# A change to a kernel

A Trainium2 kernel in Tile. Each change is traced through the code before it is run; then its result is given, and at the end why.

## The inputs

From the reference program:

~~~python
kernel_name = 'mk_seq_preln_d2_jaxref_r8_5db1d4'
~~~

The reference program's inputs, by name, type and shape:

~~~text
L0_attn_x: float32 [4, 512, 256]
L0_attn_Wq: float32 [256, 256]
L0_attn_bq: float32 [256]
L0_attn_Wkv: float32 [32, 256]
L0_attn_bkv: float32 [32]
L0_ffn_gate_w: float32 [2, 256]
L0_ffn_w_gate: float32 [2, 1024, 256]
L0_ffn_w_up: float32 [2, 1024, 256]
L0_ffn_w_down: float32 [2, 256, 1024]
L1_attn_W_xproj: float32 [48, 256]
L1_attn_W_dt: float32 [256, 32]
L1_attn_b_dt: float32 [256]
L1_attn_A_log: float32 [256, 8]
L1_attn_D_param: float32 [256]
L1_ffn_gate_w: float32 [64, 256]
L1_ffn_w_gate: float32 [64, 256, 176]
L1_ffn_w_up: float32 [64, 256, 176]
L1_ffn_w_down: float32 [64, 176, 256]
L1_ffn_sh_gate: float32 [352, 256]
L1_ffn_sh_up: float32 [352, 256]
L1_ffn_sh_down: float32 [256, 352]
~~~

## The kernel

This version passes the check below. Parts that the changes do not touch are left out, as marked.

~~~python
from contextlib import ExitStack, contextmanager
import concourse.bass as bass
import concourse.tile as tile
from concourse import mybir
from concourse._compat import with_exitstack
from concourse.masks import make_identity, make_upper_triangular
F32 = mybir.dt.float32
I32 = mybir.dt.int32
U32 = mybir.dt.uint32
BF16 = mybir.dt.bfloat16
AF = mybir.ActivationFunctionType
ALU = mybir.AluOpType
AX = mybir.AxisListType
P = 128
NB, L, D = 4, 512, 256
NJ = L // P
T = NB * L
H, HD = 16, 16
QKV = H * HD + 2 * HD
E0, FF = 2, 1024
NF = FF // P
NT0 = NJ + E0 - 1
NEAR = (2, 0, 0, 0)
RW0 = D + 2
NOBODY = 4096
NS, DTR = 8, 32
NBC = 2 * NS
NX = 2 * DTR
E1, F1, TOPK, CAP = 64, 176, 6, 64
FH = F1 // 2
FSH = 2 * F1
SH_CHUNKS = [(0, 128), (128, 128), (256, 96)]
XR = D + E1
TURNS = 30
EARLY = 24
AHEAD = 5
BEGUN = 1
PART = NB - 1
T2 = 2 * L
TP = PART * L
TL = T - T2
LEAD = 6
EPS = 1e-5
TINY = 2.0**-126
def _together(*gens):
    gens = [(g, n) for g, n in gens if n]
    done = [0] * len(gens)
    while any(d < n for d, (_, n) in zip(done, gens)):
        i = min(range(len(gens)), key=lambda k: (done[k] + 1) / gens[k][1] if done[k] < gens[k][1] else 9e9)
        gens[i][0][done[i]]()
        done[i] += 1
def _all(steps):
    try:
        while True:
            next(steps)
    except StopIteration as end:
        return end.value
def _each(steps):
    return lambda: next(steps, None)
@contextmanager
def _in_turn(tc):
    order = mybir.DependencyInfo(mybir.DependencyClass.NoSync, mybir.DependencyReason.DATA)
    traced = tc.nc.cur_bb.bb.instructions
    first = len(traced)
    yield
    last = {}
    for i in traced[first:]:
        if i.engine == mybir.EngineType.SP:
            continue
        if i.engine in last:
            tc.add_manual_dep(i, last[i.engine], order, reason="in turn")
        last[i.engine] = i.name
# ... lines 73 to 98 left out
):
    nc = tc.nc
    x_rows = x_in.rearrange("b (j p) d -> b p j d", p=P)
    const = ctx.enter_context(tc.tile_pool(name="const", bufs=1))
    keep = ctx.enter_context(tc.tile_pool(name="keep", bufs=1))
    dram = ctx.enter_context(tc.tile_pool(name="dram", bufs=1, space=bass.MemoryType.DRAM))
    xrow = dram.tile([T, XR], F32, name="xrow")
    ytabs = [dram.tile([2 * TP + P, D], F32, name=f"ytab{i}") for i in range(2)]
    ylast = dram.tile([2 * TL + P, D], F32, name="ylast")
    by_expert = [dram.tile([NT0 * P, RW0], F32, name=f"by_expert{b}") for b in range(NB)]
    back = [dram.tile([L, D], F32, name=f"back{b}") for b in range(NB)]
    xs = [keep.tile([P, NJ, D], F32, name=f"x{b}") for b in range(NB)]
    for b in range(2):
        nc.sync.dma_start(xs[b], x_rows[b])
    wqkv = const.tile([P, 2, QKV], F32, name="wqkv")
    nc.scalar.dma_start(wqkv[:, :, 0 : H * HD], wq_t.rearrange("(c p) o -> p c o", p=P))
    nc.scalar.dma_start(wqkv[:, :, H * HD : QKV], wkv_t.rearrange("(c p) o -> p c o", p=P))
    bias = const.tile([P, QKV], F32, name="bias")
    nc.scalar.dma_start(bias[:, 0 : H * HD], bq.partition_broadcast(P))
    nc.scalar.dma_start(bias[:, H * HD : QKV], bkv.partition_broadcast(P))
    gate0 = const.tile([P, 2, E0], F32, name="gate0")
    gate1 = const.tile([P, 2, E1], F32, name="gate1")
    wx = const.tile([P, 2, NX], F32, name="wx")
    wdt = const.tile([NX, D], F32, name="wdt")
    bdt = const.tile([P, 2], F32, name="bdt")
    dpar = const.tile([P, 2], F32, name="dpar")
    aneg = const.tile([P, 2, NS], F32, name="aneg")
    shg = const.tile([P, 2, FSH], F32, name="shg")
    shu = const.tile([P, 2, FSH], F32, name="shu")
    shd = const.tile([P, 3, D], F32, name="shd")
    ident = const.tile([P, P], F32, name="ident")
    make_identity(nc, ident)
    tri = const.tile([P, P], F32, name="tri")
    make_upper_triangular(nc, tri, 1.0, diag=False)
    all_ones = const.tile([P, P], F32, name="all_ones")
    nc.vector.memset(all_ones, 1.0)
    blank = const.tile([P, RW0], F32, name="blank")
    nc.vector.memset(blank, 0.0)
    nc.vector.memset(blank[:, D + 1 : RW0].bitcast(U32), NOBODY)
    token_i = const.tile([P, NJ], I32, name="token_i")
    nc.gpsimd.iota(token_i, pattern=[[P, NJ]], base=0, channel_multiplier=1)
    token = const.tile([P, NJ], F32, name="token")
    nc.vector.tensor_copy(token, token_i)
    tile_i = const.tile([P, NT0], I32, name="tile_i")
    nc.gpsimd.iota(tile_i, pattern=[[1, NT0]], base=0, channel_multiplier=0)
    tile_no = const.tile([P, NT0], F32, name="tile_no")
    nc.vector.tensor_copy(tile_no, tile_i)
    tile_at = const.tile([P, NJ], F32, name="tile_at")
    nc.vector.tensor_scalar_mul(tile_at, tile_no[:, 0:NJ], float(P))
    NK = 96
    nc.gpsimd.memset(wx[:, :, NBC:DTR], 0.0)
    sel = const.tile([NK, NBC, P], BF16, name="sel")
# ... lines 151 to 154 left out
    parts = const.tile([NK, L], BF16, name="parts")
    nc.gpsimd.memset(parts, 0.0)
    ones = const.tile([P, 1], F32, name="ones")
    nc.vector.memset(ones, 1.0)
    ends = const.tile([P, 2], F32, name="ends")
    nc.vector.memset(ends[:, 0:1], -1.0)
    nc.vector.memset(ends[:, 1:2], -2.0)
    eps = const.tile([P, 1], F32, name="eps")
    nc.vector.memset(eps, EPS)
    zero_row = blank[:, 0:D]
    rank = const.tile([P, L], F32, name="rank")
    behind_of = const.tile([P, 3], F32, name="behind_of")
# ... lines 167 to 169 left out
    iota_p = const.tile([P, 1], I32, name="iota_p")
    nc.gpsimd.iota(iota_p, pattern=[[0, 1]], base=0, channel_multiplier=1)
    odd = const.tile([P, 2], F32, name="odd")
    nc.vector.memset(odd, 0.0)
    spare = const.tile([P, 2], F32, name="spare")
# ... lines 175 to 177 left out
    lists01 = keep.tile([64, 2, CAP], F32, name="lists01")
    lists = keep.tile([64, 5, CAP], F32, name="lists")
    perm = keep.tile([64, E1], F32, name="perm")
    order = keep.tile([1, E1], I32, name="order")
    early = keep.tile([64, 1], F32, name="early")
    scores_t = keep.tile([64, 2, L], F32, name="scores_t")
    earlier = const.tile([64, E1], F32, name="earlier")
    same = const.tile([64, E1], F32, name="same")
# ... lines 186 to 198 left out
    second_of = const.tile([64, 1], F32, name="second_of")
# ... lines 200 to 202 left out
    number = const.tile([64, 1], F32, name="number")
    nc.vector.tensor_copy(number, iota_p[0:64, :])
    whole = const.tile([64, 2], F32, name="whole")
    nc.vector.memset(whole, 0.5)
    behind_done = const.tile([P, E1 // 2], F32, name="behind_done")
    nc.vector.memset(behind_done[:, 0:EARLY], float(T2))
    nc.vector.memset(behind_done[:, EARLY:], float(TP))
    masks = keep.tile([P, NJ, 2, E1], F32, name="masks")
    slot_tok = [keep.tile([P, E1 // 2], U32, name=f"slot_tok{i}") for i in range(3)]
    slot_row = [keep.tile([P, E1 // 2], U32, name=f"slot_row{i}") for i in range(3)]
    def moe_weights(g, pool):
        wgu = pool.tile([P, 2, 2, 2, F1], F32, tag="wgu", name=f"wgu{g}")
        wd = pool.tile([FH, 2, 2, D], F32, tag="wd", name=f"wd{g}")
        with tc.issue_after(chain["weights"].ins) if chain.get("weights") else ExitStack():
            e = nc.sync.value_load(order[0:1, 2 * g : 2 * g + 1], min_val=0, max_val=E1 - 2)
        pair = bass.ds(e, 2)
        nc.sync.dma_start(wgu[:, :, 0, :, :], wg1[pair].rearrange("e (p c) f -> p e c f", c=2))
        nc.sync.dma_start(wgu[:, :, 1, :, :], wu1[pair].rearrange("e (p c) f -> p e c f", c=2))
        chain["weights"] = nc.sync.dma_start(wd, wd1[pair].rearrange("e (p c) h -> p e c h", c=2))
        return wgu, wd
    with ExitStack() as st:
        first = st.enter_context(ExitStack())
        w0 = first.enter_context(tc.tile_pool(name="w0", bufs=1, side="right"))
        wk = st.enter_context(tc.tile_pool(name="wk", bufs=1))
        sm = st.enter_context(tc.tile_pool(name="sm", bufs=2))
        ps = st.enter_context(tc.tile_pool(name="ps", bufs=1, space=bass.MemoryType.PSUM))
        nc.scalar.dma_start(gate0, gate0_t.rearrange("(c p) e -> p c e", p=P))
        nc.scalar.dma_start(aneg, a_log.rearrange("(c p) n -> p c n", p=P))
        wg0 = w0.tile([P, E0, 2, FF], F32, name="wg0")
        wu0 = w0.tile([P, E0, 2, FF], F32, name="wu0")
        wd0 = w0.tile([P, E0, NF, D], F32, name="wd0")
# ... lines 234 to 243 left out
        rank_i = wk.tile([P, L], I32, tag="run", name="rank_i")
# ... lines 245 to 261 left out
        def layernorm(x, xn, name, tag="xnt", bufs=2, bank="tp"):
            stats = sm.tile([P, NJ, 6], F32, tag="stats", name=f"stats_{name}")
            mv = sm.tile([P, NJ, 2], F32, tag="mv", name=f"mv_{name}")
# ... lines 265 to 267 left out
            rstd = sm.tile([P, NJ], F32, tag="rstd", name=f"rstd_{name}")
# ... lines 269 to 275 left out
            xnt = wk.tile([P, 2, L], F32, tag=tag, name=f"xnt_{name}", bufs=bufs)
            for c in range(2):
                tp = ps.tile([P, L], F32, tag=bank, bufs=2, name=f"tp_{name}_{c}")
# ... lines 279 to 282 left out
        def zeros(i):
            with tc.issue_after(chain["fetch"].ins):
                for ytab in ytabs:
                    nc.sync.dma_start(ytab[i * P : (i + 1) * P, :], zero_row)
        stores, chain = {}, {}
        DATA = mybir.DependencyInfo(mybir.DependencyClass.Sync, mybir.DependencyReason.DATA)
        def apart(key, store):
            for other in stores.setdefault(key, []):
                tc.declare_no_dep(store.ins, other.ins, reason="the rows differ")
            stores[key].append(store)
        def behind(key, load):
            for store in stores[key]:
                tc.add_manual_dep(load.ins, store.ins.name, DATA, reason="reads the rows")
        def first_layer(b):
            x = xs[b]
            s = {}
            def attention():
                bank = "bc" if b else "tp"
                xn = wk.tile([P, NJ, D], F32, tag=("acc", "du", "delta")[b % 3], name=f"xna{b}")
                xnt = _all(layernorm(x, xn, f"a{b}", bank=bank))
                qkv = wk.tile([P, NJ, QKV], F32, tag="row", name=f"qkv{b}", bufs=3)
                for j in range(NJ):
                    pq = ps.tile([P, 512], F32, tag=bank, bufs=2, name=f"pq{b}_{j}")
# ... lines 306 to 314 left out
                prod = wk.tile(four, F32, tag="da", name=f"prod{b}", bufs=2)
                nc.vector.tensor_tensor(prod, q, k, ALU.mult)
                sc = sm.tile([P, NJ, H], F32, tag="sc", name=f"sc{b}")
                nc.vector.tensor_reduce(sc, prod, AX.X, ALU.add)
                nc.vector.tensor_scalar_mul(sc, sc, 1.0 / HD**0.5)
                ex = sm.tile([P, NJ, H], F32, tag="ex", name=f"ex{b}")
                nc.vector.tensor_tensor(ex, sc, sc, ALU.subtract)
                nc.scalar.activation(ex, ex, AF.Exp)
                rec = sm.tile([P, NJ, H], F32, tag="rec", name=f"rec{b}")
# ... lines 324 to 327 left out
            def gate():
                rows = wk.tile([P, NJ, RW0], F32, tag="row", name=f"xnf{b}", bufs=3)
                xnt = _all(layernorm(x, rows, f"f{b}"))
                pl = ps.tile([P, NJ, E0], F32, tag="tp", bufs=2, name=f"pl{b}")
# ... lines 332 to 337 left out
                pr = sm.tile(two, F32, tag="pr", name=f"pr{b}")
                nc.vector.tensor_copy(pr, pl)
                mx = sm.tile([P, NJ], F32, tag="mx", name=f"mx{b}")
# ... lines 341 to 346 left out
                m0 = sm.tile([P, NJ], F32, tag="m0", name=f"m0_{b}")
# ... lines 348 to 350 left out
                pp = ps.tile([P, 2, NJ], F32, tag="tp", bufs=2, name=f"pp{b}")
                nc.tensor.matmul(pp[:, 0, :], tri, m0, start=True, stop=True)
                nc.tensor.matmul(pp[:, 1, :], all_ones, m0, start=True, stop=True)
                upto = sm.tile([P, NJ], F32, tag="upto", name=f"upto{b}")
                nc.vector.tensor_tensor_scan(upto, all_ones[:, 0:NJ], pp[:, 1, :], 0.0, ALU.mult, ALU.add)
                before = sm.tile([P, NJ], F32, tag="before", name=f"before{b}")
                nc.vector.tensor_tensor(before, upto, pp[:, 1, :], ALU.subtract)
                nc.vector.tensor_tensor(before, before, pp[:, 0, :], ALU.add)
                begun = sm.tile([P, NJ], F32, tag="begun", name=f"begun{b}")
                tiles0 = sm.tile([P, 1], F32, tag="tiles0", name=f"tiles0_{b}")
                nc.vector.tensor_scalar(begun, tile_at, upto[:, NJ - 1 : NJ], None, ALU.is_lt, ALU.add, accum_out=tiles0)
                of1 = s["of1"] = keep.tile([1, NT0], I32, name=f"of1_{b}")
                nc.vector.tensor_scalar(of1, tile_no[0:1, :], tiles0[0:1, :], None, ALU.is_ge)
                rows0 = sm.tile([P, 1], F32, tag="rows0", name=f"rows0_{b}")
                nc.vector.tensor_scalar_mul(rows0, tiles0, float(P))
                other = sm.tile([P, NJ], F32, tag="other", name=f"other{b}")
# ... lines 367 to 369 left out
                if NEAR[b]:
# ... lines 371 to 373 left out
                    fills = s["fills"] = wk.tile(four, F32, tag="w", name=f"fills{b}", bufs=3)
# ... lines 375 to 381 left out
                    about = s["about"] = sm.tile([P, NJ, 2], F32, tag="about", name=f"about{b}", bufs=1)
                    nc.vector.tensor_copy(about[:, :, 0], rows[:, :, D])
                    nc.vector.tensor_scalar_add(about[:, :, 1], token, -float(NOBODY))
                at = sm.tile([P, NJ], U32, tag="at", name=f"at{b}")
# ... lines 386 to 401 left out
            def fetch(i):
                if i < NEAR[b]:
                    return
                xe = s["xe", i] = w0.tile([P, RW0], F32, tag="xe", name=f"xe{b}_{i}", bufs=5)
                chain["fetch"] = nc.sync.dma_start(xe, by_expert[b][bass.ts(i, P), :])
                behind(("by_expert", b), chain["fetch"])
            def turn(i):
                tp = ps.tile([P, 2, P], F32, tag="tp", bufs=2, name=f"tpe{b}_{i}")
# ... lines 410 to 422 left out
                xet = s["xet", i] = w0.tile([P, 2, P], F32, tag="xet", name=f"xet{b}_{i}", bufs=2)
# ... lines 424 to 429 left out
                pa = ps.tile([P, 2], F32, tag="tp", bufs=2, name=f"pa{b}_{i}")
# ... lines 431 to 434 left out
                prob = s["prob", i] = sm.tile([P, 1], F32, tag="prob", name=f"prob{b}_{i}")
                nc.vector.tensor_copy(prob, pa[:, 0:1])
                to = s["to", i] = sm.tile([P, 1], U32, tag="to0", name=f"to{b}_{i}")
                nc.vector.tensor_scalar_add(to, pa[:, 1:2], float(NOBODY))
            def hidden(i, f):
                pair = []
                cols = slice(f * L, (f + 1) * L)
                for w, n in ((wg0, "g"), (wu0, "u")):
                    t = ps.tile([P, L], F32, tag="gu", name=f"p{n}{b}_{i}_{f}", bufs=3)
# ... lines 444 to 447 left out
                sg = wk.tile([P, L], F32, tag="sg", name=f"sg{b}_{i}_{f}", bufs=2)
                nc.scalar.activation(sg, pair[0], AF.Silu)
                h = s["h", i, f] = w0.tile([P, L], F32, tag="h", name=f"h{b}_{i}_{f}", bufs=3)
                nc.vector.tensor_tensor(h, sg, pair[1], ALU.mult)
            def turned(i, f):
                th = ps.tile([P, NF // 2, P], F32, tag="tp", bufs=2, name=f"th{b}_{i}_{f}")
                for k in range(NF // 2):
                    nc.tensor.transpose(th[:, k, :], s["h", i, f][:, bass.ts(k, P)], ident)
                ht = s["ht", i, f] = w0.tile([P, NF // 2, P], F32, tag="ht", name=f"ht{b}_{i}_{f}", bufs=3)
                nc.scalar.copy(ht, th)
            def down(i, f):
                if f == 0:
                    s["po", i] = ps.tile([P, D], F32, tag="o", name=f"po{b}_{i}")
# ... lines 461 to 472 left out
                yo = w0.tile([P, D], F32, tag="yo", name=f"yo{b}_{i}", bufs=2)
# ... lines 474 to 485 left out
            def join():
                y = wk.tile([P, NJ, D], F32, tag="row", name=f"back{b}", bufs=3)
                load = nc.sync.dma_start(y, back[b].rearrange("(j p) d -> p j d", p=P))
                behind(("back", b), load)
                nc.vector.tensor_tensor(x, x, y, ALU.add)
            tiles = [(fetch, turn, hidden, turned, down, i) for i in range(NT0)]
            return attention, gate, tiles, join
        def gated_experts(tiles, joins):
            halves = [(t, f) for t in tiles for f in range(2)]
            def step(n):
                if n == 0:
                    for fetch, *_, i in tiles[0:3]:
                        fetch(i)
                    _, turn, *_, i = tiles[0]
                    turn(i)
                if n < len(halves):
                    (_, _, hidden, _, _, i), f = halves[n]
                    hidden(i, f)
                    if f == 0 and n // 2 + 3 < len(tiles):
                        fetch, *_, j = tiles[n // 2 + 3]
                        fetch(j)
                if 0 <= n - 1 < len(halves):
                    (*_, turned, _, i), f = halves[n - 1]
                    turned(i, f)
                if n < len(halves) and n % 2 == 0 and n // 2 + 1 < len(tiles):
                    _, turn, *_, j = tiles[n // 2 + 1]
                    turn(j)
                if 0 <= n - 2 < len(halves):
                    (*_, down, i), f = halves[n - 2]
                    down(i, f)
                    if (n - 1) % (2 * NT0) == 0 and n <= PART * 2 * NT0 + 1:
                        joins[(n - 1) // (2 * NT0) - 1]()
            return [lambda n=n: step(n) for n in range(len(halves) + 2)]
        chain = {}
        def greatest(best, v):
            for i in range(0, CAP, 8):
                nc.vector.max(best[:, i : i + 8], v)
                if i + 8 < CAP:
                    nc.vector.match_replace(v, best[:, i : i + 8], v, 0.0)
                if i % 16:
                    yield
        def second_layer(b):
            x = xs[b]
            s = {}
            def scan_inputs():
                xn = wk.tile([P, NJ, D], F32, tag="row", name=f"xns{b}", bufs=3)
                xnt = s["xnt"] = yield from layernorm(x, xn, f"s{b}")
                yield
                px = ps.tile([NX, L], F32, tag="tp", bufs=2, name=f"px{b}")
                for c in range(2):
                    nc.tensor.matmul(px, wx[:, c, :], xnt[:, c, :], start=(c == 0), stop=(c == 1))
                xd = wk.tile([NX, L], F32, tag="xd", name=f"xd{b}")
                nc.scalar.copy(xd[DTR:NX, :], px[DTR:NX, :])
                part = parts
                nc.scalar.copy(part[0:NBC, :], px[0:NBC, :])
                left = wk.tile([NBC, L], F32, tag="left", name=f"left{b}")
                nc.vector.tensor_tensor(left, px[0:NBC, :], part[0:NBC, :], ALU.subtract)
                mid = wk.tile([NBC, L], BF16, tag="mid", name=f"mid{b}")
                nc.vector.tensor_copy(mid, left)
                nc.vector.tensor_tensor(part[64 : 64 + NBC, :], left, mid, ALU.subtract)
                nc.scalar.copy(part[32 : 32 + NBC, :], mid)
                yield
                both = [P, 2, L]
                pos = wk.tile(both, F32, tag="w", name=f"sp_p{b}", bufs=3)
                ex = wk.tile(both, F32, tag="w", name=f"sp_e{b}", bufs=3)
                pds = []
                for c in range(2):
                    pd = ps.tile([P, L], F32, tag="bc", name=f"pd{b}_{c}", bufs=2)
                    pds.append(pd)
                    nc.tensor.matmul(pd, wdt[DTR:NX, bass.ts(c, P)], xd[DTR:NX, :], start=True, stop=True)
                    nc.scalar.activation(ex[:, c, :], pd, AF.Abs, bias=bdt[:, c : c + 1])
                nc.scalar.activation(ex, ex, AF.Exp, scale=-1.0)
# ... lines 558 to 560 left out
                u = wk.tile(both, F32, tag="da", name=f"sp_u{b}", bufs=2)
# ... lines 562 to 566 left out
                delta = s["delta"] = wk.tile(both, F32, tag="delta", name=f"delta{b}")
                nc.vector.tensor_tensor(delta, u, pos, ALU.add)
                du = s["du"] = wk.tile(both, F32, tag="du", name=f"du{b}")
                nc.vector.tensor_tensor(du, delta, xnt, ALU.mult)
            both = [P, 2, L]
            def row_copies(n, k):
                t = ps.tile([P, L], F32, tag="bc", name=f"bc{b}_{n}_{k}", bufs=2)
                nc.tensor.matmul(t, sel[:, k * NS + n, :], parts, start=True, stop=True)
                s["bc", k] = t.unsqueeze(1).to_broadcast(both)
            def decay(n):
                da = s["da", n] = wk.tile(both, F32, tag="da", name=f"da{b}_{n}", bufs=2)
                for c in range(2):
                    nc.scalar.activation(da[:, c, :], s["delta"][:, c, :], AF.Exp, scale=aneg[:, c, n : n + 1])
            def moved(n):
                w = s["w"] = wk.tile(both, F32, tag="w", name=f"w{b}_{n}", bufs=3)
                nc.vector.tensor_tensor(w, s["du"], s["bc", 0], ALU.mult)
            def scanned(n, c):
                da, w = s["da", n], s["w"]
                nc.vector.tensor_tensor_scan(w[:, c, :], da[:, c, :], w[:, c, :], 0.0, ALU.mult, ALU.add)
            def added(n):
                w = s["w"]
                if n == 0:
                    acc = s["acc"] = wk.tile(both, F32, tag="acc", name=f"acc{b}")
                    nc.vector.tensor_tensor(acc, w, s["bc", 1], ALU.mult)
                    for c in range(2):
                        nc.vector.scalar_tensor_tensor(
                            acc[:, c, :], s["xnt"][:, c, :], dpar[:, c : c + 1], acc[:, c, :], ALU.mult, ALU.add
                        )
                else:
                    nc.vector.tensor_tensor(w, w, s["bc", 1], ALU.mult)
                    if n == NS - 1:
                        s["last"] = w
                    elif b < PART - 1:
                        nc.gpsimd.dma_start(s["acc"], w, accum_op=ALU.add)
                    else:
                        nc.vector.tensor_tensor(s["acc"], s["acc"], w, ALU.add)
            def state(n):
                row_copies(n, 0)
                row_copies(n, 1)
                moved(n)
                decay(n)
                scanned(n, 0)
                scanned(n, 1)
                added(n)
# ... lines 611 to 625 left out
            def scan_out():
                acc = s["acc"]
                for i in range(NJ // 2):
                    half = (slice(None), slice(None), bass.ts(i, 2 * P))
                    nc.vector.tensor_tensor(acc[half], acc[half], s["last"][half], ALU.add)
                tps = []
                for i in range(NJ // 2):
                    tp = ps.tile([P, 2, D], F32, tag="tp", bufs=2, name=f"tpy{b}_{i}")
                    tps.append(tp)
                    for j in range(2):
                        for c in range(2):
                            nc.tensor.transpose(tp[:, j, bass.ts(c, P)], acc[:, c, bass.ts(2 * i + j, P)], ident)
                yield
                for i in range(NJ // 2):
                    nc.vector.tensor_tensor(x[:, 2 * i : 2 * i + 2, :], x[:, 2 * i : 2 * i + 2, :], tps[i], ALU.add)
            def scores():
                xr = s["xr"] = wk.tile([P, NJ, XR + 2], F32, tag="row", name=f"xr{b}", bufs=3)
                nc.vector.tensor_copy(xr[:, :, XR : XR + 2], ends.unsqueeze(1).to_broadcast([P, NJ, 2]))
                xnt = s["xnt3"] = yield from layernorm(x, xr, f"r{b}", "xnt3", 3)
                yield
                pl = ps.tile([P, NJ, E1], F32, tag="tp", bufs=2, name=f"pl1_{b}")
                for j in range(NJ):
                    for c in range(2):
                        nc.tensor.matmul(
                            pl[:, j, :], xnt[:, c, bass.ts(j, P)], gate1[:, c, :], start=(c == 0), stop=(c == 1)
                        )
                all_e = [P, NJ, E1]
                mx = sm.tile([P, NJ], F32, tag="mx", name=f"mx1_{b}")
                nc.vector.tensor_reduce(mx, pl, AX.X, ALU.max)
                lg = sm.tile(all_e, F32, tag="lg", name=f"lg{b}", bufs=1)
# ... lines 656 to 660 left out
                nc.vector.tensor_tensor(lg, lg, mx.unsqueeze(2).to_broadcast(all_e), ALU.mult)
                nc.vector.scalar_tensor_tensor(xr[:, :, D:XR], lg, TINY, lg, ALU.is_ge, ALU.mult)
                if b < PART:
                    keep_rows()
            rows_to = xrow[b * L : (b + 1) * L, :].rearrange("(j p) c -> p j c", p=P)
            def keep_rows():
                nc.sync.dma_start(rows_to[:, :, 0:D], s["xr"][:, :, 0:D])
            def turn_scores():
                tp = ps.tile([E1, L], F32, tag="tp", bufs=2, name=f"tps{b}")
                for j in range(NJ):
                    nc.tensor.transpose(tp[:, bass.ts(j, P)], s["xr"][:, j, D:XR], ident)
                nc.scalar.copy(scores_t[:, b % 2, :], tp)
            def keep_scores():
                pp = ps.tile([P, NJ, E1], F32, tag="tp", bufs=2, name=f"psc{b}")
                for j in range(NJ):
                    nc.tensor.matmul(pp[:, j, :], scores_t[:, b % 2, bass.ts(j, P)], perm, start=True, stop=True)
                sc = sm.tile([P, NJ, E1], F32, tag="ordered", name=f"ordered{b}", bufs=1)
                nc.scalar.copy(sc, pp)
                nc.sync.dma_start(rows_to[:, :, D:XR], sc)
            def choose():
                xr = s["xr"]
                if b == 0:
                    chain["mask"] = masks
                elif b > 1:
                    chain["mask"] = masks[:, 2 * (b % 2) : 2 * (b % 2) + 2, :, :]
                mask = chain["mask"]
                m8 = sm.tile([P, NJ, 8], F32, tag="m8", name=f"m8_{b}")
                rest = sm.tile([P, NJ, E1 + 2], F32, tag="rest", name=f"rest{b}", bufs=1)
                for j in range(NJ):
                    nc.vector.max(m8[:, j, :], xr[:, j, D:XR])
                nc.vector.tensor_copy(m8[:, :, TOPK:8], ends.unsqueeze(1).to_broadcast([P, NJ, 2]))
                for j in range(NJ):
                    nc.vector.match_replace(rest[:, j, :], m8[:, j, :], xr[:, j, D : XR + 2], -3.0)
                if b < 2:
                    nc.vector.tensor_scalar(mask[:, :, b, :], rest[:, :, 0:E1], -3.0, None, ALU.is_equal)
                else:
                    for h in range(2):
                        part = rest[:, 2 * h : 2 * h + 2, 0:E1]
                        nc.vector.tensor_scalar(mask[:, :, h, :], part, -3.0, None, ALU.is_equal)
                if b < PART:
                    turn_scores()
            def ranked(to):
                mask = chain["mask"]
                n = mask.shape[1]
                tp = ps.tile([P, n * P], F32, tag="tp", bufs=2, name=f"tpm{b}")
                for j in range(n):
                    nc.tensor.transpose(tp[:, bass.ts(j, P)], mask[:, j, :, :].rearrange("p k e -> p (k e)"), ident)
                v = wk.tile([P, L], F32, tag="run", name=f"rank{b}")[:, 0 : n * P]
                nc.vector.scalar_tensor_tensor(
                    v, rank[:, 0 : n * P], behind_of[:, b - 1 : b], tp, ALU.subtract, ALU.mult
                )
                best = sm.tile([P, CAP], F32, tag="best", name=f"best{b}", bufs=1)
                yield
                yield from greatest(best, v)
                for h in range(2):
                    nc.vector.tensor_copy(to[:, h, :], best[64 * h : 64 * h + 64, :])
            def shared(i):
                f0, fn = SH_CHUNKS[i]
                pair = []
                for w, n in ((shg, "g"), (shu, "u")):
                    t = ps.tile([P, L], F32, tag="gu", name=f"ps{n}{b}_{i}", bufs=3)
                    for c in range(2):
                        nc.tensor.matmul(
                            t[0:fn, :], w[:, c, f0 : f0 + fn], s["xnt3"][:, c, :], start=(c == 0), stop=(c == 1)
                        )
                    pair.append(t)
                sg = wk.tile([P, L], F32, tag="sg", name=f"ssg{b}_{i}", bufs=2)
                nc.scalar.activation(sg[0:fn, :], pair[0][0:fn, :], AF.Silu)
                h = mo.tile([P, L], F32, tag="sh", name=f"sh{b}_{i}", bufs=3)
                nc.vector.tensor_tensor(h[0:fn, :], sg[0:fn, :], pair[1][0:fn, :], ALU.mult)
                s["h", i] = h
            def shared_down():
                bank = {"tag": "gu", "bufs": 3} if b < PART else {"tag": "bc", "bufs": 2}
                for j in range(NJ):
                    po = ps.tile([P, D], F32, name=f"pso{b}_{j}", **bank)
                    for i, (_, fn) in enumerate(SH_CHUNKS):
                        nc.tensor.matmul(
                            po, s["h", i][0:fn, bass.ts(j, P)], shd[0:fn, i, :], start=(i == 0), stop=(i == 2)
                        )
                    nc.vector.tensor_tensor(x[:, j, :], x[:, j, :], po, ALU.add)
            states = [lambda n=n: state(n) for n in range(NS)]
            to = (None, lists01, lists[:, 1:3, :], lists[:, 3:5, :])[b]
            routing = [scores, lambda: (choose() for _ in range(1)), lambda: ranked(to)]
            more = [keep_scores] if b < PART else [keep_rows, turn_scores, keep_scores]
            shared_steps = [lambda i=i: shared(i) for i in range(3)] + [shared_down]
            return scan_inputs, states, states_in_turn, scan_out, routing, more, shared_steps
        def slots(i):
            n = (2, 3, 5)[i]
            v = wk.tile([P, L], F32, tag="run", name=f"merge{i}")[0:64, 0 : n * CAP]
            nc.vector.tensor_copy(v, (lists if i else lists01)[:, 0:n, :].rearrange("e n s -> e (n s)"))
            best = lists[:, 0, :] if i == 0 else sm.tile([64, CAP], F32, tag="slots", name=f"slots{i}", bufs=1)
            yield from greatest(best, v)
            chain["slots", i] = best
            if i == 0:
                in_order(best)
            tpt = ps.tile([CAP, E1], F32, tag="tp", bufs=2, name=f"tpt{i}")
            nc.tensor.matmul(tpt, best, perm, start=True, stop=True)
            by_pair = tpt.rearrange("s (g e) -> s e g", e=2)
            raw = sm.tile([P, E1 // 2], F32, tag="raw", name=f"raw{i}", bufs=1)
            for e in range(2):
                nc.vector.tensor_scalar(raw[64 * e : 64 * e + 64, :], by_pair[:, e, :], -1.0, float(T), ALU.mult, ALU.add)
            nc.vector.tensor_scalar_min(slot_tok[i], raw, float((T2, TP, T)[i] - 1))
            full = sm.tile([P, E1 // 2], F32, tag="full", name=f"full{i}")
            nc.vector.tensor_scalar(full, raw, float(T), None, ALU.is_lt)
            to = sm.tile([P, E1 // 2], F32, tag="to", name=f"to{i}")
            k = i // 2
            if k:
                new = sm.tile([P, E1 // 2], F32, tag="new", name="is_new")
                nc.vector.tensor_tensor(new, raw, behind_done, ALU.is_ge)
                nc.vector.tensor_tensor(full, full, new, ALU.mult)
                nc.vector.tensor_scalar(to, raw, float(T2), 0.0, ALU.subtract, ALU.max)
                nc.vector.tensor_scalar(to, to, odd[:, k : k + 1], spare[:, k : k + 1], ALU.add, ALU.subtract)
            else:
                nc.vector.tensor_scalar(to, raw, odd[:, k : k + 1], spare[:, k : k + 1], ALU.add, ALU.subtract)
            nc.vector.tensor_tensor(to, to, full, ALU.mult)
            nc.vector.tensor_scalar(slot_row[i], to, spare[:, k : k + 1], None, ALU.add)
        def in_order(best):
            full = sm.tile([64, 1], F32, tag="o_full", name="o_full", bufs=1)
            nc.vector.tensor_scalar(full, best[:, CAP - 1 : CAP], 0.0, None, ALU.is_gt)
            both = ps.tile([64, 1], F32, tag="tp", bufs=2, name="o_both")
            nc.tensor.matmul(both, same, full, start=True, stop=True)
            nc.vector.tensor_scalar(whole[:, 0:1], both, 2.0, 0.5, ALU.is_ge, ALU.mult)
            po = ps.tile([64, 3], F32, tag="tp", bufs=2, name="o_sums")
            nc.tensor.matmul(po[:, 0:2], earlier, whole, start=True, stop=True)
            nc.tensor.matmul(po[:, 2:3], all_ones[0:64, 0:64], whole[:, 0:1], start=True, stop=True)
            sums = sm.tile([64, 3], F32, tag="o_in", name="o_in", bufs=1)
            nc.vector.tensor_copy(sums, po)
            at = sm.tile([64, 4], F32, tag="o_at", name="o_at", bufs=1)
# ... lines 789 to 796 left out
            nc.vector.tensor_scalar(at[:, 3:4], at[:, 3:4], -1.0, float(T), ALU.mult, ALU.add)
            nc.vector.tensor_scalar(perm, rank[0:64, 0:E1], at[:, 3:4], None, ALU.is_equal)
            pn = ps.tile([1, E1], F32, tag="tp", bufs=2, name="o_numbers")
            nc.tensor.matmul(pn, number, perm, start=True, stop=True)
            chain["weights"] = chain["fetch"]
            nc.vector.tensor_copy(order, pn)
        NG = E1 // 2
        def routed(i, sums):
            s = {}
            def kind(g):
                return 2 if i else int(g >= EARLY)
            def gather(g):
                k = kind(g)
                n = (T2, TP, T)[k]
                assert ("slots", k) in chain
                xg = s["xg", g] = mo.tile([P, XR], F32, tag="xg", name=f"xg{i}_{g}", bufs=6)
                nc.gpsimd.indirect_dma_start(
                    out=xg,
                    out_offset=None,
                    in_=xrow[0:n, :],
                    in_offset=bass.IndirectOffsetOnAxis(ap=slot_tok[k][:, g : g + 1], axis=0),
                    bounds_check=n - 1,
                    oob_is_err=False,
                )
            def tokens(g):
                tp = ps.tile([P, 2, P], F32, tag="tp", bufs=2, name=f"mtp{i}_{g}")
                by_row = s["xg", g][:, 0:D].rearrange("s (p c) -> s c p", c=2)
                for c in range(2):
                    nc.tensor.transpose(tp[:, c, :], by_row[:, c, :], ident)
                xt = s["xt", g] = mo.tile([P, 2, P], F32, tag="xt", name=f"xt{i}_{g}")
                nc.scalar.copy(xt, tp)
            def up(g):
                wgu, _ = ahead[i, g]
                xt = s["xt", g]
                gu = ps.tile([P, 2, F1], F32, tag="gu", name=f"mgu{i}_{g}", bufs=3)
                for e in range(2):
                    rows = slice(e * CAP, (e + 1) * CAP)
                    for c in range(2):
                        nc.tensor.matmul(
                            gu[rows, :, :], xt[:, c, rows], wgu[:, e, :, c, :], start=(c == 0), stop=(c == 1)
                        )
                sg = mo.tile([P, F1], F32, tag="sg", name=f"msg{i}_{g}")
                nc.scalar.activation(sg, gu[:, 0, :], AF.Silu)
                s["gu", g] = sg, gu
            def multiply(g):
                sg, gu = s["gu", g]
                h = s["h", g] = mo.tile([P, F1], F32, tag="h", name=f"mh{i}_{g}")
                nc.vector.tensor_tensor(h, sg, gu[:, 1, :], ALU.mult)
            def turn(g):
                th = ps.tile([FH, 2, P], F32, tag="tp", bufs=2, name=f"mth{i}_{g}")
                by_row = s["h", g].rearrange("s (p c) -> s c p", c=2)
                for c in range(2):
                    nc.tensor.transpose(th[:, c, :], by_row[:, c, :], ident)
                ht = s["ht", g] = mo.tile([FH, 2, P], F32, tag="ht", name=f"mht{i}_{g}")
                nc.scalar.copy(ht, th)
            def down(g):
                _, wd = ahead[i, g]
                ht, xg = s["ht", g], s["xg", g]
                po = ps.tile([P, D], F32, tag="o", name=f"mpo{i}_{g}")
                for e in range(2):
                    rows = slice(e * CAP, (e + 1) * CAP)
                    for c in range(2):
                        nc.tensor.matmul(po[rows, :], ht[:, c, rows], wd[:, e, c, :], start=(c == 0), stop=(c == 1))
                dw = mo.tile([P, D], F32, tag="dw", name=f"mdw{i}_{g}", bufs=4)
                for e in range(2):
                    rows = slice(e * CAP, (e + 1) * CAP)
                    score = xg[rows, D + 2 * g + e : D + 2 * g + e + 1]
                    if e == 0:
                        nc.scalar.activation(dw[rows, :], po[rows, :], AF.Copy, scale=score)
                    else:
                        chain["scaled"] = nc.vector.tensor_scalar_mul(dw[rows, :], po[rows, :], score)
                nc.gpsimd.indirect_dma_start(
                    out=sums(g)[:, :],
                    out_offset=bass.IndirectOffsetOnAxis(ap=slot_row[kind(g)][:, g : g + 1], axis=0),
                    in_=dw,
                    in_offset=None,
                    bounds_check=2 * (TL if i else TP) + P - 1,
                    oob_is_err=True,
                    compute_op=ALU.add,
                )
            return gather, tokens, up, multiply, turn, down
        def by_token(tab, half, b):
            r0 = half * (tab.shape[0] - P) // 2 + b * L
            return tab[r0 : r0 + L, :].rearrange("(j p) d -> p j d", p=P)
        attend, gates, tiles, joins = zip(*(first_layer(b) for b in range(NB)))
        attend[0]()
        gates[0]()
        later_loads()
        experts = gated_experts([t for ts in tiles for t in ts], joins)
        halves = 2 * NT0
        attend[1]()
        experts.pop(0)()
        for step in experts[0:2]:
            step()
        gates[1]()
        others = [f for b in range(2, NB) for f in (attend[b], gates[b])]
        _together((experts[2 : halves - 1], halves - 3), (others, len(others)))
        experts.insert(0, None)
        for step in experts[halves : halves + LEAD]:
            step()
        zero = [lambda i=i: zeros(i) for i in range((2 * TP + P) // P)]
        layers = [second_layer(b) for b in range(NB)]
        shared, scored, routing = [], [], []
        _all(layers[0][0]())
        for b in range(PART):
            _, states, _, scan_out, next_routing, keep_scores, next_shared = layers[b]
            part = experts[(b + 1) * halves + LEAD : (b + 2) * halves + LEAD]
            shared, scored = shared + next_shared, scored + keep_scores
            if b == PART - 1:
                break
            scan = [states[0]]
            for n in range(1, NS):
                scan += [lambda n=n: _all(routing[n // 2]())] * (n % 2 and n // 2 < len(routing)) + [states[n]]
            _together((scan, len(scan)), (part, len(part)), (zero, len(zero)))
            routing, zero = next_routing[: 2 + b], []
            _all(layers[b + 1][0]())
            _all(scan_out())
        scan = [lambda f=f: _all(f()) for f in routing[0:2]] + [states[0], lambda: _all(routing[2]())]
        _together((scan, len(scan)), (part, len(part)))
        _all(slots(0))
        for step in scored[0:2]:
            step()
        first.close()
        mw0 = ctx.enter_context(tc.tile_pool(name="mw0", bufs=AHEAD, side="right", reuse_waits="tile"))
        mo = ctx.enter_context(tc.tile_pool(name="mo", bufs=2, side="right", reuse_waits="tile"))
        ahead = {(0, g): moe_weights(g, mw0) for g in range(AHEAD)}
        gather, tokens, up, multiply, turn, down = routed(0, lambda g: ytabs[g % 2 if g < TURNS else 0])
        def load_sums(b, table, engines):
            tiles = []
            for k in range(2):
                tag, bufs = [("w", 3), ("da", 2), ("w", 3), ("da", 2), ("w", 3), ("du", 1)][2 * b + k]
                y = wk.tile([P, NJ, D], F32, tag=tag, name=f"y{b}_{table}_{k}", bufs=bufs)
                engines[k].dma_start(y, by_token(ytabs[table], k, b))
                tiles.append(y)
            return tiles
        second = []
        def begin():
            for g in range(3):
                gather(g)
            tokens(0)
        def end(g):
            down(g)
            if g + AHEAD < NG:
                ahead[0, g + AHEAD] = moe_weights(g + AHEAD, mw0)
            if g == TURNS:
                second.extend(load_sums(b, 1, (nc.sync, nc.sync)) for b in range(PART))
            if g == NG - 1:
                with tc.issue_after(chain["scaled"].ins):
                    for b, tiles in enumerate(second):
                        for y in tiles:
                            nc.vector.tensor_tensor(xs[b], xs[b], y, ALU.add)
        pairs = [begin]
        for g in range(NG + 2):
            if g + 3 < NG:
                pairs.append(lambda g=g: gather(g + 3))
            if g < NG:
                pairs.append(lambda g=g: up(g))
            if 0 <= g - 1 < NG:
                pairs.append(lambda g=g: turn(g - 1))
            if g + 1 < NG:
                pairs.append(lambda g=g: tokens(g + 1))
            if g < NG:
                pairs.append(lambda g=g: multiply(g))
            if 0 <= g - 2 < NG:
                pairs.append(lambda g=g: end(g - 2))
        def more():
            pc = ps.tile([E1, 2], F32, tag="tp", bufs=2, name="pc")
# ... lines 964 to 969 left out
            left = sm.tile([E1, 2], F32, tag="left_open", name="left_open", bufs=1)
            nc.vector.scalar_tensor_tensor(
                left[:, 0:1], chain["slots", 0][:, CAP - 1 : CAP], 0.0, early, ALU.is_equal, ALU.mult
            )
            nc.vector.scalar_tensor_tensor(
                left[:, 1:2], chain["slots", 1][:, CAP - 1 : CAP], 0.0, left[:, 0:1], ALU.is_equal, ALU.max
            )
            nc.vector.tensor_tensor(left, left, pc, ALU.mult)
            new = sm.tile([E1, 1], F32, tag="count", name="count", bufs=1)
            nc.vector.tensor_reduce(new, left, AX.X, ALU.add)
            pn = ps.tile([1, 1], F32, tag="tp", bufs=2, name="pn")
            nc.tensor.matmul(pn, new, ones[0:E1, :], start=True, stop=True)
            chain["new"] = keep.tile([1, 1], I32, name="count_new")
            nc.vector.tensor_copy(chain["new"], pn)
        _, _, in_turn, scan_out, routing, _, _ = layers[PART - 1]
        inputs, _, last_in_turn, last_out, last_routing, late, last_shared = layers[PART]
        scan3, scan4 = _each(in_turn(BEGUN)), _each(last_in_turn(0))
        ins, out3, out4 = _each(inputs()), _each(scan_out()), _each(last_out())
        scored3, chosen3, ranked3 = (_each(f()) for f in routing)
        scored4, chosen4 = (_each(f()) for f in last_routing[0:2])
        slots3 = _each(slots(1))
        A, B = (2.4, scan3), (3.6, scan3)
        work = [(0.1, scan3), A, B, A, B, A, (1.2, joins[PART]), B, (2.0, ins), A, B, (2.0, ins), A, B, A, B, A, B]
        A, B = (2.4, scan4), (3.6, scan4)
        work += [(2.0, ins), (1.4, out3), (0.1, ins), (1.4, out3), (2.4, scored3), (2.0, ins), (1.8, scored3)]
        work += [(3.6, ins), (0.1, scan4), (0.9, scored3), A, (1.5, scored3), B, (2.3, chosen3), A, (0.5, ranked3)]
        work += [(1.8, ranked3)] * 2 + [B] + [(1.8, ranked3)] * 3 + [(1.8, slots3)] * 2 + [A]
        work += [(1.8, slots3)] * 3 + [(0.1, scored[2])]
        rest = [B] + [A, B] * (NS - 3)
        for n, item in enumerate(rest):
            part = shared[n * len(shared) // len(rest) : (n + 1) * len(shared) // len(rest)]
            work += [item] + [(1.0, step) for step in part]
        work += [(1.4, out4), (1.4, out4), (2.4, scored4), (1.8, scored4), (0.9, scored4), (1.5, scored4), (2.3, chosen4)]
        work += [(0.5, more)]
        with _in_turn(tc):
            for _, step in work[0:5]:
                step()
            total, spent, n = sum(t for t, _ in work[5:]), 0.0, 0
            for t, step in work[5:]:
                step()
                spent += t
                while n < len(pairs) * spent / total:
                    pairs[n]()
                    n += 1
            assert n == len(pairs)
        for step in last_shared:
            step()
        sums = [load_sums(b, 0, (nc.sync, nc.sync)) for b in range(PART)]
        for b in range(PART):
            for y in sums[b]:
                nc.vector.tensor_tensor(xs[b], xs[b], y, ALU.add)
            stored = nc.sync.dma_start(out[b].rearrange("(j p) d -> p j d", p=P), xs[b])
        nc.scalar.dma_start(out[PART].rearrange("(j p) d -> p j d", p=P), xs[PART])
        with tc.issue_after(stored.ins):
            any_new = nc.values_load(chain["new"][0:1, 0:1], min_val=0, max_val=2 * T * TOPK)
        with tc.If(any_new > 0):
            for i in range((2 * TL + P) // P):
                nc.sync.dma_start(ylast[i * P : (i + 1) * P, :], zero_row)
            chain["weights"] = None
            for step in late:
                step()
            _all(last_routing[2]())
            _all(slots(2))
            gather, tokens, up, multiply, turn, down = routed(1, lambda g: ylast)
            for g in range(NG):
                ahead[1, g] = moe_weights(g, mw0)
                for step in (gather, tokens, up, multiply, turn, down):
                    step(g)
            for b in range(PART - 1, NB):
                for k in range(2):
                    y = wk.tile([P, NJ, D], F32, tag="w", name=f"yl{b}_{k}", bufs=3)
                    nc.sync.dma_start(y, by_token(ylast, k, b - PART + 1))
                    nc.vector.tensor_tensor(xs[b], xs[b], y, ALU.add)
                nc.scalar.dma_start(out[b].rearrange("(j p) d -> p j d", p=P), xs[b])
_INS = [
# ... lines 1045 to 1066 left out
def kernel(**inputs):
# ... lines 1068 to 1074 left out
    for name, order in _INS:
        a = _np.asarray(inputs[name])
        a = _np.ascontiguousarray(a if order is None else a.transpose(order))
        arrays[f"in_{name}_dram"] = a
        args.append(nc.dram_tensor(f"in_{name}_dram", a.shape, _mybir.dt.from_np(a.dtype), kind="ExternalInput").ap())
    args.append(nc.dram_tensor("out_0_dram", (NB, L, D), _mybir.dt.float32, kind="ExternalOutput").ap())
# ... lines 1081 to 1085 left out
~~~

## The check

Each version is built for the chip and then run in the instruction-level simulator with its race detector on. The run must end, and the outputs must be finite and agree with the reference within bounds. A version can fail by a data race, a semaphore race, a deadlock, NaN or inf, wrong values, a read of memory that it has not written, or a refusal by the build. The simulator fills memory that was never written with NaN and refuses most reads of bytes that still belong to an earlier tile. Tile gives a tile its slot at its first write; tiles of one tag take their slots in the order in which the code first writes them, while other ready work may be reordered; a deadlock over slots is found when the kernel is built.

## Change 1, to the kernel above

~~~diff
--- before.py
+++ after.py
@@ -34,7 +34,6 @@
 TURNS = 30
 EARLY = 24
 AHEAD = 5
-BEGUN = 1
 PART = NB - 1
 T2 = 2 * L
 TP = PART * L
@@ -670,13 +669,6 @@
                 for j in range(NJ):
                     nc.tensor.transpose(tp[:, bass.ts(j, P)], s["xr"][:, j, D:XR], ident)
                 nc.scalar.copy(scores_t[:, b % 2, :], tp)
-            def keep_scores():
-                pp = ps.tile([P, NJ, E1], F32, tag="tp", bufs=2, name=f"psc{b}")
-                for j in range(NJ):
-                    nc.tensor.matmul(pp[:, j, :], scores_t[:, b % 2, bass.ts(j, P)], perm, start=True, stop=True)
-                sc = sm.tile([P, NJ, E1], F32, tag="ordered", name=f"ordered{b}", bufs=1)
-                nc.scalar.copy(sc, pp)
-                nc.sync.dma_start(rows_to[:, :, D:XR], sc)
             def choose():
                 xr = s["xr"]
                 if b == 0:
@@ -741,9 +733,19 @@
             states = [lambda n=n: state(n) for n in range(NS)]
             to = (None, lists01, lists[:, 1:3, :], lists[:, 3:5, :])[b]
             routing = [scores, lambda: (choose() for _ in range(1)), lambda: ranked(to)]
-            more = [keep_scores] if b < PART else [keep_rows, turn_scores, keep_scores]
+            more = [] if b < PART else [keep_rows, turn_scores, lambda: keep_scores(b, 1)]
             shared_steps = [lambda i=i: shared(i) for i in range(3)] + [shared_down]
             return scan_inputs, states, states_in_turn, scan_out, routing, more, shared_steps
+        def keep_scores(b, n):
+            pp = ps.tile([P, n * NJ, E1], F32, tag="tp", bufs=2, name=f"psc{b}")
+            for k in range(n):
+                for j in range(NJ):
+                    turned = scores_t[:, (b + k) % 2, bass.ts(j, P)]
+                    nc.tensor.matmul(pp[:, k * NJ + j, :], turned, perm, start=True, stop=True)
+            sc = wk.tile([P, 2 * NJ, E1], F32, tag="run", name=f"ordered{b}")[:, 0 : n * NJ, :]
+            nc.scalar.copy(sc, pp)
+            rows = xrow[b * L : (b + n) * L, D:XR].rearrange("(j p) c -> p j c", p=P)
+            nc.sync.dma_start(rows, sc)
         def slots(i):
             n = (2, 3, 5)[i]
             v = wk.tile([P, L], F32, tag="run", name=f"merge{i}")[0:64, 0 : n * CAP]
@@ -896,12 +898,12 @@
             step()
         zero = [lambda i=i: zeros(i) for i in range((2 * TP + P) // P)]
         layers = [second_layer(b) for b in range(NB)]
-        shared, scored, routing = [], [], []
+        shared, routing = [], []
         _all(layers[0][0]())
         for b in range(PART):
-            _, states, _, scan_out, next_routing, keep_scores, next_shared = layers[b]
+            _, states, _, scan_out, next_routing, _, next_shared = layers[b]
             part = experts[(b + 1) * halves + LEAD : (b + 2) * halves + LEAD]
-            shared, scored = shared + next_shared, scored + keep_scores
+            shared = shared + next_shared
             if b == PART - 1:
                 break
             scan = [states[0]]
@@ -911,15 +913,15 @@
             routing, zero = next_routing[: 2 + b], []
             _all(layers[b + 1][0]())
             _all(scan_out())
-        scan = [lambda f=f: _all(f()) for f in routing[0:2]] + [states[0], lambda: _all(routing[2]())]
-        _together((scan, len(scan)), (part, len(part)))
-        _all(slots(0))
-        for step in scored[0:2]:
+        ranked2 = _each(routing[2]())
+        routing = [lambda f=f: _all(f()) for f in routing[0:2]] + [ranked2]
+        _together((routing, len(routing)), (part[0:4], 4))
+        for step in part[4:]:
             step()
         first.close()
         mw0 = ctx.enter_context(tc.tile_pool(name="mw0", bufs=AHEAD, side="right", reuse_waits="tile"))
         mo = ctx.enter_context(tc.tile_pool(name="mo", bufs=2, side="right", reuse_waits="tile"))
-        ahead = {(0, g): moe_weights(g, mw0) for g in range(AHEAD)}
+        ahead = {}
         gather, tokens, up, multiply, turn, down = routed(0, lambda g: ytabs[g % 2 if g < TURNS else 0])
         def load_sums(b, table, engines):
             tiles = []
@@ -983,29 +985,33 @@
             nc.vector.tensor_copy(chain["new"], pn)
         _, _, in_turn, scan_out, routing, _, _ = layers[PART - 1]
         inputs, _, last_in_turn, last_out, last_routing, late, last_shared = layers[PART]
-        scan3, scan4 = _each(in_turn(BEGUN)), _each(last_in_turn(0))
+        scan3, scan4 = _each(in_turn(0)), _each(last_in_turn(0))
         ins, out3, out4 = _each(inputs()), _each(scan_out()), _each(last_out())
         scored3, chosen3, ranked3 = (_each(f()) for f in routing)
         scored4, chosen4 = (_each(f()) for f in last_routing[0:2])
-        slots3 = _each(slots(1))
+        slots2, slots3 = _each(slots(0)), _each(slots(1))
+        shares = iter(shared)
+        share = lambda: next(shares)()
+        begin2 = [ranked2, share, ranked2, ranked2, share, ranked2, ranked2, slots2, share] + [slots2] * 4
+        begin2 += [lambda: keep_scores(0, 2), lambda: ahead.update({(0, g): moe_weights(g, mw0) for g in range(AHEAD)})]
+        begin2 += [scan3, scan3, share, scan3, share, share]
         A, B = (2.4, scan3), (3.6, scan3)
-        work = [(0.1, scan3), A, B, A, B, A, (1.2, joins[PART]), B, (2.0, ins), A, B, (2.0, ins), A, B, A, B, A, B]
+        work = [A, (1.0, share), B, (1.5, share), A, B, A, (1.2, joins[PART]), B, (2.0, ins), A, B]
+        work += [(2.0, ins), A, B, A, B, A, B]
         A, B = (2.4, scan4), (3.6, scan4)
         work += [(2.0, ins), (1.4, out3), (0.1, ins), (1.4, out3), (2.4, scored3), (2.0, ins), (1.8, scored3)]
         work += [(3.6, ins), (0.1, scan4), (0.9, scored3), A, (1.5, scored3), B, (2.3, chosen3), A, (0.5, ranked3)]
         work += [(1.8, ranked3)] * 2 + [B] + [(1.8, ranked3)] * 3 + [(1.8, slots3)] * 2 + [A]
-        work += [(1.8, slots3)] * 3 + [(0.1, scored[2])]
+        work += [(1.8, slots3)] * 3 + [(0.1, lambda: keep_scores(2, 1))]
         rest = [B] + [A, B] * (NS - 3)
         for n, item in enumerate(rest):
-            part = shared[n * len(shared) // len(rest) : (n + 1) * len(shared) // len(rest)]
-            work += [item] + [(1.0, step) for step in part]
-        work += [(1.4, out4), (1.4, out4), (2.4, scored4), (1.8, scored4), (0.9, scored4), (1.5, scored4), (2.3, chosen4)]
-        work += [(0.5, more)]
+            work += [item] + [(1.0, share)] * ((n + 1) * 4 // len(rest) - n * 4 // len(rest))
+        work += [(4.0, step) for step in (out4, out4, scored4, scored4, scored4, scored4, chosen4, more)]
         with _in_turn(tc):
-            for _, step in work[0:5]:
+            for step in begin2:
                 step()
-            total, spent, n = sum(t for t, _ in work[5:]), 0.0, 0
-            for t, step in work[5:]:
+            total, spent, n = sum(t for t, _ in work), 0.0, 0
+            for t, step in work:
                 step()
                 spent += t
                 while n < len(pairs) * spent / total:
~~~

### Trace

1. The hunks, in order.
- `BEGUN` goes.
- The nested `keep_scores` (tag `ordered` in `sm`, one batch) goes.
- `more` becomes empty for b < 3; for b = 3 it calls `keep_scores(b, 1)`. A new outer `keep_scores(b, n)` writes a `tp` PSUM tile [P, n*4, 64], a `run` tile of `wk`, and `xrow[b*L:(b+n)*L, D:XR]`.
- `scored` and its unpacking go.
- Layer 1's `ranked` becomes a stepper, `ranked2`; `states[0]` and `slots(0)` leave the stretch before `first.close()`; `ahead` starts empty.
- `scan3` starts at 0; `begin2` runs inside `_in_turn`; shared steps come from an iterator; the weights of the last 8 work items become 4.0.

2. Shapes of `keep_scores(0, 2)`. `pp` is 8*64*4 = 2048 bytes, exactly one bank, and the Trainium skill's PSUM page limits a matmul output to one bank. Each of the 8 matmuls has `start=True, stop=True` on its own 64 columns. `start` clears bits over the bank but not data, and no group accumulates across matmuls, so earlier columns keep their values. Operands are [64,128] and [64,64] in SBUF; ScalarE reads PSUM and writes SBUF. All are legal.

3. Indices. For k = 0, 1, `scores_t[:, (0+k) % 2]` holds batches 0 and 1, written by `turn_scores` at `b % 2`. Column block k*4+j goes to rows (k*4+j)*128+p, matching `"(j p) c -> p j c"` with j = 8. For (2, 1) slot 0 holds batch 2, written in `chosen3`; for (3, 1) slot 1 is rewritten by the `turn_scores` in `late` just before. Could `chosen3` overwrite slot 0 before batch 0 is read? `keep_scores(0, 2)` stands in `begin2`, ahead of it in the code, so Tile orders the write after the read.

4. Tag `run`, one slot in `wk`. `sc` is [P, 8, 64], 2 KiB, the size of a [P, L] fp32 tile. First writes in code order: `rank1`, `merge0`, `ordered0`, `rank2`, `merge1`, `ordered2`, then in the `If` `ordered3`, `rank3`, `merge2`. Is any still read after the next is first written? `rank1` ends with `greatest` in `ranked2`, `merge0` with `greatest` in `slots2`, `ordered0` with its DMA. `rank2` finishes before `slots3` starts, and `slots3` before `keep_scores(2, 1)`. For n = 1 only columns 0:4 are written and only those are read. In the printed lines no pair of lifetimes crosses.

5. Generator counts. `ranked` yields once, and `greatest` yields at i = 8, 24, 40, 56, so exhaustion takes 6 calls. One is in `routing` and `begin2` has 1+2+2 = 5: six, so `lists01` is complete before `slots2`. `slots(0)` yields 4 times and needs 5 calls; `begin2` gives 1+4 = 5. So `chain["slots", 0]`, `perm`, `order`, `slot_tok[0]` and `chain["weights"]` exist before `keep_scores(0, 2)` and `moe_weights`.

6. Scan counts; the body of `states_in_turn` is partly left out. Layer 3 starts at 0 and is called 1 + 5 + 11 = 17 times, which is 1 + 2*8. The old layer 2, starting at 1, had 1 + 14 = 1 + 2*7. The new one has 3 calls in `begin2`, 8 in the first work list and 6 in the next: 17, the count of a start at 0. State 0 creates `acc` through `added(0)`, and the inputs of layer 2 were emitted at the end of the b = 1 trip. This agrees.

7. Shares. `shared` has 12 steps. `begin2` takes 3 + 3 = 6, the first work list 2, and the `rest` formula telescopes to 4. So steps 1–8 are layers 0 and 1, whose `xnt3` exists, and 9–12 are layer 2, after `scored3` has made its `xnt3`. The last trip with len(rest) = 11 gives 4 - 3 = 1. `mo`, used for `sh`, is created before `begin2` runs. Layer 3's `xnt3` is the fourth of 3 slots; layer 0's was last read by share 3, far ahead.

8. Experts. NT0 = 5, `halves` = 10, and the list has 42 entries. `part` is entries 36..41, six long; `part[0:4]` runs with routing and two follow. `joins[2]` was called at n = 31, earlier. All uses of `w0` are emitted before `first.close()`. `slots(0)` and state 0, now after it, allocate from `wk`, `sm` and `ps` in their printed lines.

9. Gathers against writes of `xrow`. `begin` is emitted after the first work item, so after `keep_scores(0, 2)`; batches 0 and 1 are fully written, and gathers with k = 0 read only `xrow[0:T2]`. `ahead` is filled by then too. For k = 1, `gather(24)` is pair 10 + 6*19 = 124 of 189. Weights: 29.7, +20 = 49.7, +11.1 = 60.8, +17.3 = 78.1, +18.6 = 96.7, +5.5 = 102.2 through `keep_scores(2, 1)`, +37.6 = 139.8, +32 = 171.8. Just before that call n reaches at most 189*102.1/171.8 = 112.3, so pair 124 comes later. Both the assertion and the written scores hold.

10. Late pairs. `end(30)` is pair 187 and `end(31)` pair 188. Before `more` the bound is 189*167.8/171.8 = 184.6, so pairs 185–188 follow `more`. The `load_sums` tiles take all three `w`, both `da` and `du`: does a scan still need them? `scan4` ended at 139.8 and `out4` is earlier as well, so no slot is wanted back before the sums release it. The `If` block's `w` tiles come after.

11. Order on engines under `_in_turn`. `begin2` chains instructions per engine in code order. A slot deadlock needs a tile whose slot is released later in code. `bc` has two slots, used by scan steps only, with shares on `gu`. `gu` has three: an open `up` holds one and a share takes two, or four in sequence in `shared_down`, each released by its own vector add. Free slots are handed from the pool, so one held by `up` does not block the other two. SP is exempt from the chain, but its `value_load` reads `order` through a tracked tile. No cycle appears.

12. Names and ending. The loop no longer binds `keep_scores`, so the lambda finds the outer function. `_` takes 7 entries properly. `ranked2` is created before `routing` is rebound. The final bound (189*spent)/total is the same form as before; rounding upward could index past the list, but no such rounding is shown.

13. Weighing. No fault follows from the printed lines. The riskiest access is `gather(24)` reading batch 2's scores; the weight sum of step 9 closes it, with pair 124 well past 112. Next is the shared `run` slot, closed by the disjoint lifetimes of step 4. Residual risk lies in the unprinted bodies and slot scheduling. The forecast is a pass.

Verdict before the run: it passes the check (chance of passing: 85 in 100).

### Result

The version passed the check. It also gave the right result on a Trainium2 chip.

## Why change 1 passed

A near version read memory that it had not written, or went out of bounds:

~~~text
RuntimeError: Attempt to read data for sbuf tensor order_157 (id: 44) accessed memory that's uninitialized
~~~

From that version to this one:

~~~diff
--- before.py
+++ after.py
@@ -922,5 +922,5 @@
         mw0 = ctx.enter_context(tc.tile_pool(name="mw0", bufs=AHEAD, side="right", reuse_waits="tile"))
         mo = ctx.enter_context(tc.tile_pool(name="mo", bufs=2, side="right", reuse_waits="tile"))
-        ahead = {(0, g): moe_weights(g, mw0) for g in range(AHEAD)}
+        ahead = {}
         gather, tokens, up, multiply, turn, down = routed(0, lambda g: ytabs[g % 2 if g < TURNS else 0])
         def load_sums(b, table, engines):
@@ -994,5 +994,6 @@
         share = lambda: next(shares)()
         begin2 = [ranked2, share, ranked2, ranked2, share, ranked2, ranked2, slots2, share] + [slots2] * 4
-        begin2 += [lambda: keep_scores(0, 2), scan3, scan3, share, scan3, share, share]
+        begin2 += [lambda: keep_scores(0, 2), lambda: ahead.update({(0, g): moe_weights(g, mw0) for g in range(AHEAD)})]
+        begin2 += [scan3, scan3, share, scan3, share, share]
         A, B = (2.4, scan3), (3.6, scan3)
         work = [A, (1.0, share), B, (1.5, share), A, B, A, (1.2, joins[PART]), B, (2.0, ins), A, B]
~~~

The easiest place to break was the first expert-weight prefetch. `moe_weights` runs `nc.sync.value_load(order[0:1, 2 * g : 2 * g + 1], ...)`. The printed writer of `order` is `nc.vector.tensor_copy(order, pn)` in `in_order`, which `slots(0)` calls after `greatest` is exhausted. `greatest` yields at i = 8, 24, 40, 56, so `slots2` needs five calls to pass that point; `begin2` makes 1 + 4.

In the kernel before the change, `_all(slots(0))` stood ahead of the `ahead` dictionary. The change moves it into `begin2`, so the prefetch has to follow. Here `ahead = {}` stands at the old place and `ahead.update({(0, g): moe_weights(g, mw0) ...})` comes after the fifth `slots2`.

The near version kept the eager dictionary before `begin2`. Its loads were traced before any write of `order`, so Tile had no earlier writer to make them wait for. The message names `order_157` as uninitialized, which fits these lines directly. The rule comes from the code and the message: a tracked tile gives a read only the writers traced before it.

The enlarged `keep_scores(0, 2)` also holds: `pp` is 8 * 64 * 4 = 2048 bytes, one PSUM bank, and it is emitted before the first gather.

The trace in hindsight. The forecast was right. Step 5 decided it: six `ranked2` calls and five `slots2` calls put `order` before `moe_weights`.

Step 11 is false in "`bc` has two slots, used by scan steps only": `scan_inputs` also takes `pd` with `tag="bc"`, and its steps `ins` stand in `work`. Step 4 is false in "First writes in code order: `rank1`": `rank_i` also carries tag `run` and comes before it.

Step 6 is false in "is partly left out": none of the body of `states_in_turn` is printed. Step 6 rested on that unprinted body, step 11 on a partial view of slot use, step 12 on rounding not shown. The pass settles these for the build and simulator: no slot deadlock and no index past `pairs`. The chip result was also right.

To carry over. When a generator that fills a table is moved later in a kernel, check that every helper reading that table is called, in code order, after the call that exhausts the generator. Count the yields to find that call.
